# A change to a kernel

A Trainium2 kernel in raw Bass. Each change is traced through the code before it is run; then its result is given, and at the end why.

## The inputs

From the reference program:

~~~python
kernel_name = 'mk_conv_preact_d1_conv_nhwc768_r4_1a7e5a'
~~~

The reference program's inputs, by name, type and shape:

~~~text
x: float32 [2, 16, 32, 192]
L0_conv_wq: float32 [192, 192]
L0_conv_bq: float32 [192]
L0_conv_wk: float32 [192, 192]
L0_conv_bk: float32 [192]
L0_conv_wv: float32 [192, 192]
L0_conv_bv: float32 [192]
L0_conv_wo: float32 [192, 192]
L0_conv_bo: float32 [192]
L0_conv_attn_biases: float32 [12, 2]
L0_conv_ln1_g: float32 [192]
L0_conv_ln1_b: float32 [192]
L0_conv_ln3_g: float32 [192]
L0_conv_ln3_b: float32 [192]
L0_conv_w1: float32 [192, 768]
L0_conv_b1: float32 [768]
L0_conv_w2: float32 [768, 192]
L0_conv_b2: float32 [192]
~~~

## The kernel

This version passes the check below.

~~~python
import concourse.bass as bass
from concourse import mybir
from contextlib import ExitStack
fp32 = mybir.dt.float32
fp32r = mybir.dt.float32r
int32 = mybir.dt.int32
ALU = mybir.AluOpType
ACT = mybir.ActivationFunctionType
AX = mybir.AxisListType
P = 128
B, C, S, D = 2, 16, 32, 192
T = C * S
NT = T // P
NH, HD = 12, 16
F = 768
NF = F // P
GROUPS, GW = 32, D // 32
GJ = 4
NG = NH // GJ
EPS = 1e-5
KA, KB = P, D - P
DQK = 2 * D
ROW_BIAS, ROW_MAX, ROWS = 64, 98, 100
VW = 32
COL = {}
_at = 0
for _name, _n in (("ident", P), ("cos", NT * 4), ("sin", NT * 4), ("nsin", NT * 4), ("g1", 2), ("c1", 2), ("g3", 2), ("c3", 2), ("b1", NF), ("qscale", 1), ("low", 1), ("ca", 1), ("cb", 1), ("ab0", NH), ("ab1", NH)):
    COL[_name] = (_at, _at + _n)
    _at += _n
NSMALL = _at
NW = 3 * D + D + F
NWS = 3 * D + F
NROW = 3 * D + D + D
NPROB = 12
PER = GJ * NT
EXP_LAG = 24
PV_BANK, FILL_BANKS, EXP_BANKS, MAX_BANKS = 0, (1, 2), (3, 4), (5, 6, 7)
def schedule():
    head = [("sum", 0, 0), ("gn", 0, 0), ("centre", 0, 0), ("sum", 0, 1), ("gn", 0, 1), ("var", 0, 0), ("scale", 0, 0)]
    head += [("stats1", 0, t) for t in range(NT)] + [("wbias", 0, 0), ("wsplit", 0, 0), ("wbias", 0, 2)]
    head += [("z1", 0, t) for t in range(NT)] + [("norm1", 0, c) for c in range(2)]
    head += [("sum", 1, 0), ("low1", 0, 0), ("low1", 0, 1), ("wbias", 0, 1), ("gn", 1, 0), ("centre", 1, 0)]
    head += [("proj", 0, 0), ("proj", 0, 1), ("sum", 1, 1), ("proj", 0, 2), ("proj", 0, 3), ("gn", 1, 1)]
    head += [("tr_qk", 0, 0), ("tr_qk", 0, 1), ("var", 1, 0), ("tr_qk", 0, 2)]
    head += [("stack", 0, i) for i in range(4)]
    slots = {}
    def put(k, *steps):
        slots.setdefault(k, []).extend(steps)
    units = NH * NT
    for k in range(B * units):
        b, u = divmod(k, units)
        put(k, ("max", b, u))
        if u % PER == PER - 1:
            put(k, ("split", b, u // PER))
            put(k + 2, ("maxrow", b, u // PER))
        put(EXP_LAG + k, ("exp", b, u))
        put(EXP_LAG + k + 2, ("pv", b, u))
        if u % PER == PER - 1 and k < B * units - 1:
            put(EXP_LAG + k + 5, ("tr_o", b, u // PER))
    fill = [(1, ("stack", 0, 4)), (2, ("stack", 0, 5)), (3, ("stack", 0, 6)), (4, ("stack", 0, 7)),
            (3, ("proj", 0, NT)), (6, ("proj", 0, NT + 1)), (14, ("wsplit", 0, 1)), (0, ("scale", 1, 0)),
            (16, ("norm1", 1, 0)), (17, ("norm1", 1, 1)), (16, ("low1", 1, 0)), (17, ("low1", 1, 1)),
            (36, ("proj", 1, NT)), (39, ("proj", 1, NT + 1))]
    fill += [(7 + t, ("stats1", 1, t)) for t in range(NT)] + [(12 + t, ("z1", 1, t)) for t in range(NT)]
    fill += [(19 + 2 * n, ("proj", 1, n)) for n in range(NT)] + [(29 + 2 * n, ("tr_qk", 1, n)) for n in range(NG)]
    done = EXP_LAG + units
    fill += [(done + 16, ("tr_attn", 0, 0)), (done + 18, ("tr_attn", 0, 1)), (done + 21, ("out", 0, 0)),
             (done + 24, ("out", 0, 1)), (done + 38, ("norm3", 0, 0)), (done + 39, ("low3", 0, 0)),
             (done + 40, ("norm3", 0, 1)), (done + 41, ("low3", 0, 1))]
    fill += [(done + 26 + t, ("stats3", 0, t)) for t in range(NT)] + [(done + 32 + t, ("z3", 0, t)) for t in range(NT)]
    for k, step in fill:
        put(k, step)
    middle = sorted(((k, step) for k in slots for step in slots[k]), key=lambda at: at[0])
    up0, up1 = ([("up", b, n) for n in range(NF)] for b in range(B))
    tail = (up0[:2] + [("tr_o", B - 1, NG - 1)] + up0[2:3] + [("tr_attn", 1, c) for c in range(2)] + up0[3:5]
            + [("out", 1, n) for n in range(2)] + up0[5:] + [("stats3", 1, t) for t in range(NT)]
            + [("z3", 1, t) for t in range(NT)] + [("down", 0, n) for n in range(2)]
            + [("norm3", 1, 0), ("norm3", 1, 1), ("low3", 1, 0), ("low3", 1, 1)] + up1 + [("down", 1, n) for n in range(2)])
    return head, middle, tail
HEAD, SLOTS, TAIL = schedule()
MIDDLE = [step for _, step in SLOTS]
STEPS = HEAD + MIDDLE + TAIL
LATER = {"act": {"norm1": 1, "tr_qk": 1, "maxrow": 1, "pv": 1, "tr_attn": 1, "norm3": 1, "stack": 1},
         "dve": {"proj": 1, "tr_qk": 2, "low1": 2, "low3": 2, "tr_o": 2, "out": 2}}
def order(engine):
    return HEAD + [step for _, step in sorted(SLOTS, key=lambda at: at[0] + LATER[engine].get(at[1][0], 0))] + TAIL
GROUP_LIST = [(b, g) for b in range(B) for g in range(NG)]
FILLING = ("wbias", "gn", "norm1", "norm3", "proj", "tr_qk", "stack", "maxrow", "pv", "tr_o", "tr_attn", "out", "up", "down")
def banks():
    bank, turn, before, last = {}, {}, {}, {}
    for part in (HEAD, MIDDLE, TAIL):
        n = 0
        for step in part:
            kind, b, i = step
            if kind not in FILLING:
                continue
            if kind == "pv" and i % PER:
                for table in (bank, turn):
                    table[step] = table[(kind, b, i - 1)]
                continue
            if part is MIDDLE and kind == "pv":
                k = PV_BANK
            else:
                k = FILL_BANKS[n % 2] if part is MIDDLE else n % 8
                n += 1
            bank[step] = k
            before[step] = last.get(k)
            turn[step] = turn[last[k]] + 1 if k in last else 1
            last[k] = step
    return bank, turn, before
BANK, TURN, BEFORE = banks()
HEAD_LAST = {BANK[s]: s for s in HEAD if s in BANK}
LOAD_AFTER = {}
for _b, _h in ((_b, _h) for _b in range(B) for _h in range(NH) if _b or _h >= GJ):
    _need = [("tr_qk", _b, _h // GJ)]
    if _b:
        _need.append(("exp", 0, PER * (_h // GJ) + PER - GJ + _h % GJ))
    LOAD_AFTER.setdefault(max(_need, key=STEPS.index), []).append((_b, _h))
NTH = {}
for _s in STEPS:
    NTH[_s] = 1 + sum(1 for t in NTH if t[0] == _s[0])
for _s in STEPS:
    if _s[0] == "pv":
        NTH[_s] = NG * _s[1] + _s[2] // PER + 1
def build(nc, x, small, wa, wb, w2, rows, keyrows, out):
    ctx = ExitStack()
    with ctx:
        def sb(name, shape, dt=fp32):
            return ctx.enter_context(nc.sbuf_tensor(name, shape, dt))
        def sem(name):
            return ctx.enter_context(nc.semaphore(name))
        x_sb = sb("x_sb", [P, B, NT, D])
        y_sb = sb("y_sb", [P, B, NT, D])
        small_sb = sb("small_sb", [P, NSMALL])
        wa_sb = sb("wa_sb", [KA, NW])
        wb_sb = sb("wb_sb", [P, NW])
        wa_h = sb("wa_h", [KA, NWS], fp32r)
        wa_l = sb("wa_l", [KA, NWS], fp32r)
        wb_h = sb("wb_h", [P, NWS], fp32r)
        wb_l = sb("wb_l", [P, NWS], fp32r)
        w2_sb = sb("w2_sb", [P, NF, D])
        rows_sb = sb("rows_sb", [P, NROW])
        keyrows_sb = sb("keyrows_sb", [P, T])
        mean_w = sb("mean_w", [P, P])
        squares = sb("squares", [P, NT, D])
        y_out = squares
        sums = sb("sums", [P, GROUPS])
        z_sb = sb("z_sb", [P, NT, D])
        n1 = [sb(f"n1_{k}", [P, T], fp32r) for k in ("high", "low", "rest")]
        n3 = [sb(f"n3_{k}", [P, T], fp32r) for k in ("high", "low", "rest")]
        at_a, at_b = wa_sb[:, 0:T], wb_sb[0:KB, 0:T]
        qk_sb = sb("qk_sb", [P, NT, 2 * NH, HD])
        rot = sb("rot", [P, 2, 2, 2 * NH, 2, 4])
        v_sb = sb("v_sb", [P, B, NT, NH, VW])
        qk_h = sb("qk_h", [P, 3, T], fp32r)
        qk_l = sb("qk_l", [P, 3, T], fp32r)
        q_st = sb("q_st", [P, NH, T], fp32r)
        k_st = sb("k_st", [P, NH, T], fp32r)
        probs = sb("probs", [P, NPROB, T])
        negmax = sb("negmax", [P, NT, GJ])
        negmax_p = sb("negmax_p", [P, NT, 2, GJ])
        maxrow = sb("maxrow", [2 * GJ, T], fp32r)
        o_sb = keyrows_sb
        b1_sb = sb("b1_sb", [P, NF])
        sq = sb("sq", [P, GROUPS])
        rec = sb("rec", [P, NT, GJ])
        spare = qk_sb[:, :, :, :].rearrange("p t h d -> p (t h d)").rearrange("p (a t c) -> p a t c", a=2, t=NT)
        attn, flat = spare[:, 0], spare[:, 1]
        hid_sb = sb("hid_sb", [P, B, NF, T])
        sel = n3[0:2]
        stat_g = sb("stat_g", [P, 2, GROUPS])
        stat = sb("stat", [P, NT, 6])
        mv = sb("mv", [P, NT, 2])
        newton = sb("newton", [P, 2, GROUPS])
        rstd = sb("rstd", [P, NT])
        pool_v = sb("pool_v", [P, GROUPS])
        half = sb("half", [P, GROUPS])
        coef = sb("coef", [P, 4, NH])
        ps = [ctx.enter_context(nc.psum_tensor(f"bank{i}", [P, T], fp32))[:, :] for i in range(8)]
        scr = nc.dram_tensor("qk_scratch", (B, NG, 2 * GJ, 3 * HD, T), fp32, kind="Internal").ap()
        x_in = [sem(f"x_in{b}") for b in range(B)]
        small_in = sem("small_in")
        key_in = sem("key_in")
        w_in = sem("w_in")
        w2_in = sem("w2_in")
        rows_in = sem("rows_in")
        filled = [sem(f"filled{i}") for i in range(8)]
        const_ok = sem("const_ok")
        v_ones = sem("v_ones")
        centred = sem("centred")
        stats_ok = sem("stats_ok")
        rstd_ok = sem("rstd_ok")
        eps_ok = sem("eps_ok")
        squared = sem("squared")
        vars_ok = sem("vars_ok")
        gn_ok = sem("gn_ok")
        z_ok = sem("z_ok")
        n1h_ok = sem("n1h_ok")
        n1l_ok = sem("n1l_ok")
        n3h_ok = sem("n3h_ok")
        n3l_ok = sem("n3l_ok")
        at_ok = sem("at_ok")
        wh_ok = [sem(f"wh_ok{i}") for i in range(2)]
        wl_ok = [sem(f"wl_ok{i}") for i in range(2)]
        w_scaled = sem("w_scaled")
        wbias_ok = sem("wbias_ok")
        summed = sem("summed")
        std_ok = sem("std_ok")
        proj_ok = sem("proj_ok")
        rope_ok = [sem(f"rope_ok{t}") for t in range(NT)]
        h_ok = sem("h_ok")
        l_ok = sem("l_ok")
        scr_ok = [sem(f"scr_ok{c}") for c in range(3)]
        st_ok = [sem(f"st_ok{h}") for h in range(NH)]
        st_const = sem("st_const")
        st_bias = sem("st_bias")
        coef_ok = sem("coef_ok")
        max_filled = sem("max_filled")
        max_ok = sem("max_ok")
        split_ok = sem("split_ok")
        mrow_ok = sem("mrow_ok")
        st_max = [sem(f"st_max{g}") for g in range(NG)]
        exp_filled = sem("exp_filled")
        exp_ok = sem("exp_ok")
        o_ok = sem("o_ok")
        attn_ok = sem("attn_ok")
        flat_ok = sem("flat_ok")
        ybo_ok = sem("ybo_ok")
        xb2_ok = sem("xb2_ok")
        res_ok = sem("res_ok")
        hid_ok = sem("hid_ok")
        out_ok = sem("out_ok")
        stored = sem("stored")
        pool_v_ok = sem("pool_v_ok")
        rot_ok = [sem(f"rot_ok{e}") for e in range(2)]
        sel_ok = sem("sel_ok")
        stacked = sem("stacked")
        pv_used = sem("pv_used")
        dve_chain = sem("dve_chain")
        block = ctx.enter_context(nc.Block())
        read = {"wbias": wbias_ok, "norm1": n1l_ok, "tr_attn": at_ok, "norm3": n3l_ok, "proj": proj_ok, "tr_qk": l_ok, "stack": stacked,
                "maxrow": mrow_ok, "pv": o_ok, "tr_o": attn_ok, "out": flat_ok, "up": hid_ok, "down": out_ok}
        def wait_read(eng, step):
            kind, b, n = step
            if kind == "gn":
                eng.wait_ge((centred, vars_ok)[n], b + 1)
            else:
                eng.wait_ge(read[kind], NTH[step])
        def wait_filled(eng, step):
            eng.wait_ge(filled[BANK[step]], TURN[step])
        def col(name, rows_=slice(None)):
            return small_sb[rows_, COL[name][0]:COL[name][1]]
        def view(ap, *dims):
            return bass.AP(tensor=ap.tensor, offset=ap.offset, ap=[list(ap.ap[0]), *[list(d) for d in dims]])
        def work(step):
            return ps[BANK[step]]
        WRITES = 48
        ROPES = ([(0, 1), (0, 3)], [(0, 0), (0, 2)] + [(1, t) for t in range(NT)])
        def rope(eng, e, b, n):
            times = ROPES[e].index((b, n))
            before = ROPES[e][times - 1] if times else None
            eng.wait_ge(proj_ok, (NT + 2) * b + n + 1)
            low, high = qk_sb[:, n, :, 0:4], qk_sb[:, n, :, 8:12]
            both = view(qk_sb[:, n], [HD, 2 * NH], [HD // 2, 2], [1, 4])
            own, partner = rot[:, e, 0], rot[:, e, 1]
            at = slice(4 * n, 4 * n + 4)
            if before:
                eng.wait_ge(rope_ok[before[1]], before[0] + 1)
            eng.tensor_tensor(own, both, view(col("cos")[:, at], [0, 2 * NH], [0, 2], [1, 4]), ALU.mult)\
               .then_inc(rot_ok[e], 1)
            eng.tensor_tensor(partner[:, :, 0, :], high, view(col("nsin")[:, at], [0, 2 * NH], [1, 4]), ALU.mult)\
               .then_inc(rot_ok[e], 1)
            eng.tensor_tensor(partner[:, :, 1, :], low, view(col("sin")[:, at], [0, 2 * NH], [1, 4]), ALU.mult)\
               .then_inc(rot_ok[e], 1)
            eng.wait_ge(rot_ok[e], 3 * (times + 1))
            eng.tensor_tensor(both, own, partner, ALU.add).then_inc(rope_ok[n], 1)
        def wait_stacks(eng, b, h):
            if b == 0 and h < GJ:
                eng.wait_ge(stacked, 2 * (h + 1))
            else:
                eng.wait_ge(st_ok[h], 32 * (b + (h >= GJ)))
        def wait_pv(eng, i):
            g, u = divmod(i, PER)
            if u == PER - 1:
                wait_filled(eng, ("pv", g // NG, PER * (g % NG) + u))
            else:
                eng.wait_ge(pv_used, (PER - 1) * g + u + 1)
        PIECES = ((0, 3 * D, 0, col("g1")), (4 * D, 4 * D + F, 3 * D, col("g3")))
        def weights_low(eng, which):
            lo, hi, at, gain = PIECES[which]
            for w, high, dst, c in ((wa_sb, wa_h, wa_l, 0), (wb_sb, wb_h, wb_l, 1)):
                eng.wait_ge(wh_ok[which], c + 1)
                eng.scalar_tensor_tensor(out=dst[:, at:at + hi - lo], in0=w[:, lo:hi], scalar=gain[:, c:c + 1],
                                         in1=high[:, at:at + hi - lo].bitcast(fp32),
                                         op0=ALU.mult, op1=ALU.subtract).then_inc(wl_ok[which], 1)
        def scale(eng, b):
            eng.wait_ge(squared, b + 1)
            yv = view(y_sb[:, b], [D, NT], [GW, GROUPS], [1, GW])
            eng.tensor_tensor(yv, yv, view(stat_g[:, 1, :], [0, NT], [1, GROUPS], [0, GW]), ALU.mult)\
               .then_inc(gn_ok, 1)
        @block.sync
        def _(sp):
            tokens = "b (v c) s d -> b (c s) v d"
            xv, ov = x.rearrange(tokens, v=NT), out.rearrange(tokens, v=NT)
            sp.dma_start(x_sb[:, 0], xv[0]).then_inc(x_in[0], 16)
            sp.dma_start(wa_sb[:], wa).then_inc(w_in, 16)
            for half_ in range(2):
                sp.dma_start(wb_sb[KB * half_:KB * (half_ + 1), :], wb).then_inc(w_in, 16)
            sp.dma_start(rows_sb[:], rows.partition_broadcast(P)).then_inc(rows_in, 16)
            sp.dma_start(x_sb[:, 1], xv[1]).then_inc(x_in[1], 16)
            sp.dma_start(keyrows_sb[ROW_BIAS:ROWS, :], keyrows).then_inc(key_in, 16)
            sp.dma_start(w2_sb[:], w2).then_inc(w2_in, 16)
            sp.wait_ge(key_in, 16)
            sp.dma_start(k_st[ROW_BIAS:ROWS, :, :].bitcast(fp32),
                         view(keyrows_sb[ROW_BIAS:ROWS, :], [0, NH], [1, T])).then_inc(st_const, 16)
            def load_head(b, h):
                sp.wait_ge(scr_ok[h // GJ], WRITES * (b + (h >= GJ)))
                if b:
                    sp.wait_ge(exp_ok, PER * (h // GJ) + PER - GJ + h % GJ + 1)
                for st, at, step_, start in ((q_st, h % GJ, 0, 1), (k_st, GJ + h % GJ, 1, 0)):
                    src = scr[b, h // GJ, at, HD * start:HD * (start + 1), :]
                    src = bass.AP(tensor=src.tensor, offset=src.offset, ap=[[step_ * HD * T, 2], [T, 2 * HD], [1, T]])
                    sp.dma_start(st[0:ROW_BIAS, h, :].bitcast(fp32), src).then_inc(st_ok[h], 16)
            for step in STEPS:
                kind, b, n = step
                if kind == "tr_qk" and (b or n):
                    for src, ok, row, first in ((qk_h, h_ok, 1, 0), (qk_l, l_ok, 2, 0), (qk_l, l_ok, 0, GJ)):
                        sp.wait_ge(ok, NG * b + n + 1)
                        sp.dma_start(scr[b, n, first:, HD * row:HD * (row + 1), :],
                                     src[HD * first:P, n, :].bitcast(fp32)).then_inc(scr_ok[n], 16)
                for lb, lh in LOAD_AFTER.get(step, []):
                    load_head(lb, lh)
                if kind == "maxrow":
                    sp.wait_ge(mrow_ok, NG * b + n + 1)
                    for part in range(2):
                        dst = q_st[ROW_MAX + part:ROW_MAX + part + 1, GJ * n:GJ * (n + 1), :].bitcast(fp32)
                        sp.dma_start(dst, maxrow[GJ * part:GJ * (part + 1), :].bitcast(fp32)).then_inc(st_max[n], 16)
                if kind == "down":
                    sp.wait_ge(out_ok, 2 * b + n + 1)
                    sp.dma_start(ov[b][:, 2 * n:2 * n + 2], y_out[:, 2 * n:2 * n + 2, :]).then_inc(stored, 16)
            sp.wait_ge(stored, 16 * 2 * B)
        @block.gpsimd
        def _(pool):
            pool.memset(mean_w[:], 1.0 / (T * GW)).then_inc(const_ok, 1)
            pool.memset(v_sb[:], 1.0).then_inc(v_ones, 1)
            pool.memset(half[:], -0.5).then_inc(eps_ok, 1)
            pool.wait_ge(rows_in, 16)
            pool.wait_ge(eps_ok, 1)
            rstds = 0
            for part in range(2):
                pool.memset(sel[part][:].bitcast(fp32), 0.0).then_inc(sel_ok, 1)
            pool.wait_ge(sel_ok, 2)
            pool.wait_ge(small_in, 16)
            for part, k, first, apart, times in ((0, 0, 0, 2, 2), (1, 0, 1, 2, 2), (0, 1, 1, 1, 2), (1, 1, 0, 3, 2)):
                dst = view(sel[part][:, 64 * k + HD * first:], [2 * 64, GJ], [HD * apart, times], [1, HD])
                src = view(col("ident")[:, GJ * HD * k:], [HD, GJ], [0, times], [1, HD])
                pool.tensor_copy(dst, src).then_inc(sel_ok, 1)
            def rsqrt(dst, var, n):
                v = pool_v[:, 0:n]
                pool.tensor_scalar(v, var, EPS, None, ALU.add).then_inc(pool_v_ok, 1)
                pool.wait_ge(pool_v_ok, rstds + 1)
                pool.tensor_tensor(dst, v, half[:, 0:n], ALU.pow).then_inc(rstd_ok, 1)
                pool.wait_ge(rstd_ok, rstds + 1)
            for step in STEPS:
                kind, b, n = step
                if step == ("var", 1, 0):
                    pool.wait_ge(vars_ok, b + 1)
                    rsqrt(stat_g[:, 1, :], stat_g[:, 0, :], GROUPS)
                    rstds += 1
                if step == ("scale", 1, 0):
                    scale(pool, b)
                if step == ("wsplit", 0, 1):
                    lo, hi, at, gain = PIECES[1]
                    pool.wait_ge(wbias_ok, 3)
                    for c, (w, high, dst) in enumerate(((wa_sb, wa_h, wa_l), (wb_sb, wb_h, wb_l))):
                        pool.wait_ge(wh_ok[1], c + 1)
                        pool.tensor_scalar(w[:, lo:hi], w[:, lo:hi], gain[:, c:c + 1], None, ALU.mult)\
                            .then_inc(w_scaled, 1)
                        pool.wait_ge(w_scaled, c + 1)
                        pool.tensor_tensor(dst[:, at:at + hi - lo], w[:, lo:hi], high[:, at:at + hi - lo].bitcast(fp32),
                                           ALU.subtract).then_inc(wl_ok[1], 1)
                if kind == "proj" and (b, n) in ROPES[1]:
                    rope(pool, 1, b, n)
                if kind in ("stats1", "stats3") and n == NT - 1:
                    pool.wait_ge(stats_ok, b + 1 + (B if kind == "stats3" else 0))
                    rsqrt(rstd[:], mv[:, :, 1], NT)
                    rstds += 1
                if step in (("norm1", 1, 1), ("tr_qk", 1, NG - 1)):
                    b = int(kind == "tr_qk")
                    pool.wait_ge(centred, b + 1)
                    b2r = view(rows_sb[:, NROW - D:NROW], [0, NT], [1, D])
                    pool.tensor_tensor(x_sb[:, b], x_sb[:, b], b2r, ALU.add).then_inc(xb2_ok, 1)
                    pool.wait_ge(z_ok, NT * (b + 1))
                    bor = view(rows_sb[:, 3 * D:4 * D], [0, NT], [1, D])
                    pool.tensor_tensor(y_sb[:, b], y_sb[:, b], bor, ALU.add).then_inc(ybo_ok, 1)
                if kind == "z3" and n == 0:
                    pool.wait_ge(flat_ok, 2 * b + 2)
                    pool.wait_ge(xb2_ok, b + 1)
                    pool.tensor_tensor(x_sb[:, b], flat, x_sb[:, b], ALU.add).then_inc(res_ok, 1)
        @block.scalar
        def _(act):
            act.dma_start(small_sb[:], small).then_inc(small_in, 16)
            def weights_high(which):
                act.wait_ge(small_in, 16)
                lo, hi, at, gain = PIECES[which]
                for w, dst, c in ((wa_sb, wa_h, 0), (wb_sb, wb_h, 1)):
                    act.activation(dst[:, at:at + hi - lo], w[:, lo:hi], ACT.Copy, scale=gain[:, c:c + 1])\
                       .then_inc(wh_ok[which], 1)
            act.wait_ge(const_ok, 1)
            act.activation(sq[:, 0:1], mean_w[:, 0:1], ACT.Sqrt).then_inc(std_ok, 1)
            exps = 0
            for step in order("act"):
                kind, b, n = step
                if kind == "centre":
                    act.wait_ge(centred, b + 1)
                    if b:
                        act.wait_ge(summed, 2)
                    act.activation(squares[:], y_sb[:, b], ACT.Square).then_inc(squared, 1)
                if step == ("var", 0, 0):
                    act.wait_ge(vars_ok, 1)
                    act.wait_ge(std_ok, 1)
                    act.activation(sq[:], newton[:, 0, :], ACT.Sqrt).then_inc(std_ok, 1)
                    act.wait_ge(w_in, 48)
                    weights_high(0)
                bias_heads = range(GJ) if step == ("wbias", 0, 2) else range(GJ + 2 * n, GJ + 2 * n + 2) if kind == "proj" and b == 0 and n < NT else ()
                if bias_heads:
                    act.wait_ge(coef_ok, 1)
                    act.wait_ge(key_in, 16)
                    for h in bias_heads:
                        act.activation(q_st[ROW_BIAS:ROW_MAX, h, :], keyrows_sb[ROW_BIAS:ROW_MAX, :], ACT.Copy,
                                       scale=coef[ROW_BIAS:ROW_MAX, 3, h:h + 1]).then_inc(st_bias, 1)
                if step == ("wsplit", 0, 1):
                    weights_high(1)
                if kind in ("norm1", "norm3"):
                    wait_filled(act, step)
                    if b:
                        wait_filled(act, ("proj", 0, NT + 1) if kind == "norm1" else ("up", 0, NF - 1))
                    elif kind == "norm3":
                        wait_filled(act, ("stack", 0, 2 * GJ - 1))
                    m, dst = ((KA, (n1, n3)[kind == "norm3"][0]), (KB, (n1, n3)[kind == "norm3"][2]))[n]
                    act.activation(dst[0:m, :], work(step)[0:m, :], ACT.Copy)\
                       .then_inc(n1h_ok if kind == "norm1" else n3h_ok, 1)
                if kind == "tr_qk":
                    wait_filled(act, step)
                    if b and n:
                        act.wait_ge(scr_ok[n], WRITES)
                    elif b:
                        wait_filled(act, ("stack", 0, 2 * GJ - 1))
                    act.activation(qk_h[:, n, :], work(step), ACT.Copy, scale=col("qscale")).then_inc(h_ok, 1)
                if kind == "stack":
                    wait_filled(act, step)
                    act.activation((q_st, k_st)[n % 2][0:ROW_BIAS, n // 2, :], work(step)[0:ROW_BIAS, :], ACT.Copy)\
                       .then_inc(stacked, 1)
                if kind == "maxrow":
                    wait_filled(act, step)
                    if NTH[step] > 1:
                        pb, pg = GROUP_LIST[NTH[step] - 2]
                        act.wait_ge(st_max[pg], 32 * (pb + 1))
                    act.activation(maxrow[:], work(step)[0:2 * GJ, :], ACT.Copy).then_inc(mrow_ok, 1)
                if kind == "exp":
                    if exps >= NPROB:
                        wait_pv(act, exps - NPROB)
                    act.wait_ge(exp_filled, exps + 1)
                    act.activation(probs[:, exps % NPROB, :], ps[EXP_BANKS[exps % len(EXP_BANKS)]], ACT.Exp).then_inc(exp_ok, 1)
                    exps += 1
                if kind == "pv" and n % PER == PER - 1:
                    wait_filled(act, step)
                    if NTH[step] > 1:
                        wait_filled(act, ("tr_o", *GROUP_LIST[NTH[step] - 2]))
                    act.wait_ge(st_const, 16)
                    act.activation(o_sb[:], work(step), ACT.Copy).then_inc(o_ok, 1)
                if kind == "tr_attn":
                    wait_filled(act, step)
                    if b:
                        wait_filled(act, ("out", 0, 1))
                    m, dst = ((KA, at_a), (KB, at_b))[n]
                    act.wait_ge(wl_ok[0], 2)
                    act.wait_ge(wbias_ok, 2)
                    act.activation(dst, work(step)[0:m, :], ACT.Copy).then_inc(at_ok, 1)
                if kind == "up":
                    wait_filled(act, step)
                    act.wait_ge(wbias_ok, 3)
                    act.activation(hid_sb[:, b, n, :], work(step), ACT.Gelu, bias=b1_sb[:, n:n + 1]).then_inc(hid_ok, 1)
        @block.tensor
        def _(pe):
            ident = col("ident")
            def turn(step, src, m, ok=None, count=0):
                for t in range(NT):
                    if ok is rope_ok:
                        pe.wait_ge(rope_ok[t], count + 1)
                    elif ok is not None:
                        pe.wait_ge(ok, count + t + 1)
                    mm = pe.transpose(work(step)[0:m, P * t:P * (t + 1)], src(t), ident)
                return mm
            def contract(dst, left, right):
                pairs = ((0, 0), (0, 1), (1, 0), (2, 2), (2, 3))
                for k, (i, j) in enumerate(pairs):
                    mm = pe.matmul(dst, left(i), right(j), start=(k == 0), stop=(k == len(pairs) - 1))
                return mm
            def weights(lo, hi):
                return lambda j: (wa_h, wa_l, wb_h, wb_l)[j][:, lo:hi]
            def tile(t):
                return slice(P * t, P * (t + 1))
            pe.wait_ge(const_ok, 1)
            maxs = exps = 0
            for step in STEPS:
                kind, b, n = step
                if kind in FILLING:
                    if BEFORE.get(step):
                        wait_read(pe, BEFORE[step])
                    if step in TAIL and BANK[step] in EXP_BANKS + MAX_BANKS:
                        pe.wait_ge(exp_ok if BANK[step] in EXP_BANKS else max_ok, NT * NH * B)
                    w = work(step)
                if kind == "wbias":
                    pe.wait_ge(small_in, 16)
                    pe.wait_ge(w_in, 48)
                    parts = ((0, wa_sb, KA), (1, wb_sb, KB))
                    lo, hi = ((0, DQK), (DQK, 3 * D), (0, 0))[n]
                    for c, wt, m in parts if n < 2 else ():
                        mm = pe.matmul(w[:, 0:hi - lo], view(col("c1", slice(0, m))[:, c:c + 1], [0, P]),
                                       wt[0:m, lo:hi], start=(c == 0), stop=(c == 1))
                    for j in range(NF if n == 2 else 0):
                        for c, wt, m in parts:
                            mm = pe.matmul(w[:, j:j + 1], wt[0:m, 4 * D + P * j:4 * D + P * (j + 1)],
                                           col("c3", slice(0, m))[:, c:c + 1], start=(c == 0), stop=(c == 1))
                if kind == "gn":
                    pe.wait_ge(summed, 2 * b + n + 1)
                    mm = pe.matmul(w[:, 0:GROUPS], mean_w[:], sums[:], start=True, stop=True)
                if kind in ("norm1", "norm3"):
                    if n == 0:
                        pe.wait_ge(small_in, 16)
                    lo, hi = ((0, KA), (KA, D))[n]
                    mm = turn(step, lambda t: z_sb[:, t, lo:hi], hi - lo, z_ok, NT * (b + (B if kind == "norm3" else 0)))
                if kind == "proj":
                    pe.wait_ge(n1h_ok, 2 * b + 2)
                    pe.wait_ge(n1l_ok, 2 * b + 2)
                    pe.wait_ge(wh_ok[0], 2)
                    pe.wait_ge(wl_ok[0], 2)
                    if n < NT:
                        mm = contract(w[:, 0:DQK], lambda i: n1[i][:, tile(n)], weights(0, DQK))
                    else:
                        for k in range(2):
                            mm = contract(w[:, D * k:D * (k + 1)], lambda i: n1[i][:, tile(2 * (n - NT) + k)],
                                          weights(DQK, 3 * D))
                if kind == "stack":
                    pe.wait_ge(sel_ok, 6)
                    pe.wait_ge(l_ok, 1)
                    for part, src in enumerate((qk_h, qk_l)):
                        mm = pe.matmul(w[0:ROW_BIAS, :], sel[part][:, 64 * n:64 * (n + 1)], src[:, 0, :],
                                       start=(part == 0), stop=(part == 1))
                if kind == "tr_qk":
                    mm = turn(step, lambda t: view(qk_sb[:, t, 2 * GJ * n, :], [1, P]), P, rope_ok, b)
                if kind == "maxrow":
                    pe.wait_ge(split_ok, NTH[step])
                    mm = turn(step, lambda t: negmax_p[:, t].rearrange("p a j -> p (a j)"), 2 * GJ)
                if kind == "max":
                    h, t = divmod(n, NT)
                    wait_stacks(pe, b, h)
                    pe.wait_ge(st_const, 16)
                    pe.wait_ge(st_bias, h + 1)
                    bank = MAX_BANKS[maxs % len(MAX_BANKS)]
                    if maxs >= len(MAX_BANKS):
                        pe.wait_ge(max_ok, maxs + 1 - len(MAX_BANKS))
                    elif bank in HEAD_LAST:
                        wait_read(pe, HEAD_LAST[bank])
                    pe.matmul(ps[bank], q_st[0:ROW_MAX, h, tile(t)], k_st[0:ROW_MAX, h, :],
                              start=True, stop=True).then_inc(max_filled, 1)
                    maxs += 1
                if kind == "exp":
                    t, h = n % PER // GJ, n // PER * GJ + n % GJ
                    pe.wait_ge(st_max[h // GJ], 32 * (b + 1))
                    bank = EXP_BANKS[exps % len(EXP_BANKS)]
                    if exps >= len(EXP_BANKS):
                        pe.wait_ge(exp_ok, exps + 1 - len(EXP_BANKS))
                    elif bank in HEAD_LAST:
                        wait_read(pe, HEAD_LAST[bank])
                    pe.matmul(ps[bank], k_st[0:ROWS, h, tile(t)], q_st[0:ROWS, h, :],
                              start=True, stop=True).then_inc(exp_filled, 1)
                    exps += 1
                if kind == "pv":
                    t, j = divmod(n % PER, GJ)
                    i = NH * NT * b + n
                    if n % PER == 0:
                        pe.wait_ge(proj_ok, (NT + 2) * (b + 1))
                    pe.wait_ge(exp_ok, i + 1)
                    mm = pe.matmul(w[VW * j:VW * (j + 1), :], v_sb[:, b, t, n // PER * GJ + j, :], probs[:, i % NPROB, :],
                                   start=(t == 0), stop=(t == NT - 1), tile_position=(0, VW * j))
                if kind == "tr_o":
                    pe.wait_ge(o_ok, NTH[step])
                    mm = turn(step, lambda t: o_sb[:, tile(t)], P)
                if kind == "tr_attn":
                    pe.wait_ge(attn_ok, NG * (b + 1))
                    lo, hi = ((0, KA), (KA, D))[n]
                    mm = turn(step, lambda t: attn[:, t, lo:hi], hi - lo)
                if kind == "out":
                    pe.wait_ge(at_ok, 2 * (b + 1))
                    for k in range(2):
                        pe.matmul(w[:, D * k:D * (k + 1)], at_a[:, tile(2 * n + k)], wa_sb[:, 3 * D:4 * D],
                                  start=True, stop=False)
                        mm = pe.matmul(w[:, D * k:D * (k + 1)], at_b[:, tile(2 * n + k)], wb_sb[0:KB, 3 * D:4 * D],
                                       start=False, stop=True)
                if kind == "up":
                    pe.wait_ge(n3h_ok, 2 * (b + 1))
                    pe.wait_ge(n3l_ok, 2 * (b + 1))
                    pe.wait_ge(wh_ok[1], 2)
                    pe.wait_ge(wl_ok[1], 2)
                    lo = 3 * D + P * n
                    pairs = ((0, 0), (1, 0), (0, 1), (2, 2), (3, 2))
                    for k, (i, j) in enumerate(pairs):
                        mm = pe.matmul(w, weights(lo, lo + P)(i), n3[j][:], start=(k == 0), stop=(k == len(pairs) - 1))
                if kind == "down":
                    pe.wait_ge(w2_in, 16)
                    pe.wait_ge(hid_ok, NF * (b + 1))
                    for k in range(2):
                        for f in range(NF):
                            mm = pe.matmul(w[:, D * k:D * (k + 1)], hid_sb[:, b, f, tile(2 * n + k)], w2_sb[:, f, :],
                                           start=(f == 0), stop=(f == NF - 1))
                if kind == "pv" and n % PER < PER - 1:
                    mm.then_inc(pv_used, 1)
                elif kind in FILLING:
                    mm.then_inc(filled[BANK[step]], 1)
        @block.vector
        def _(dve):
            links = [0]
            def link(ins):
                links[0] += 1
                ins.then_inc(dve_chain, 1)
                dve.wait_ge(dve_chain, links[0])
            def sum_groups(src, count):
                dve.wait_ge(*count)
                dve.tensor_reduce(sums[:], view(src, [GW, GROUPS], [D, NT], [1, GW]), AX.XY, ALU.add).then_inc(summed, 1)
            def stats(src, t):
                dve.bn_stats(stat[:, t, :], src[:, t, :]).then_inc(dve_chain, 1)
                links[0] += 1
                if t == NT - 1:
                    dve.wait_ge(dve_chain, links[0])
                    for k in range(NT):
                        dve.bn_aggr(mv[:, k, :], stat[:, k, :])\
                           .then_inc(*((stats_ok, 1) if k == NT - 1 else (dve_chain, 1)))
                    links[0] += NT - 1
            def normed(src, t, count):
                dve.wait_ge(rstd_ok, count)
                dve.tensor_scalar(z_sb[:, t, :], src[:, t, :], mv[:, t, 0:1], rstd[:, t:t + 1],
                                  ALU.subtract, ALU.mult).then_inc(z_ok, 1)
            def coefficients():
                dve.wait_ge(small_in, 16)
                r = slice(ROW_BIAS, ROW_MAX)
                link(dve.tensor_scalar(coef[r, 0, :], col("ab0", r), col("ca", r), None, ALU.mult))
                link(dve.scalar_tensor_tensor(out=coef[r, 1, :], in0=col("ab1", r), scalar=col("cb", r),
                                              in1=coef[r, 0, :], op0=ALU.mult, op1=ALU.add))
                link(dve.tensor_copy(coef[r, 2, :].bitcast(fp32r), coef[r, 1, :]))
                link(dve.tensor_scalar(coef[r, 0, :], coef[r, 2, :], col("low", r), None, ALU.mult))
                dve.tensor_tensor(coef[r, 3, :], coef[r, 1, :], coef[r, 0, :], ALU.subtract).then_inc(coef_ok, 1)
            maxs = 0
            for step in order("dve"):
                kind, b, n = step
                if kind == "sum" and n == 0:
                    if b:
                        wait_filled(dve, ("gn", 0, 1))
                    sum_groups(x_sb[:, b], (x_in[b], 16))
                if kind == "centre":
                    wait_filled(dve, ("gn", b, 0))
                    dve.tensor_tensor(y_sb[:, b], view(x_sb[:, b], [D, NT], [GW, GROUPS], [1, GW]),
                                      view(work(("gn", b, 0)), [0, NT], [1, GROUPS], [0, GW]), ALU.subtract)\
                       .then_inc(centred, 1)
                    if b == 0:
                        coefficients()
                if kind == "sum" and n == 1:
                    wait_filled(dve, ("gn", b, 0))
                    sum_groups(squares[:], (squared, b + 1))
                if kind == "var":
                    var_step = ("gn", b, 1)
                    wait_filled(dve, var_step)
                    if b:
                        dve.tensor_copy(stat_g[:, 0, :], work(var_step)[:, 0:GROUPS]).then_inc(vars_ok, 1)
                    else:
                        v, t, r = newton[:, 0, :], newton[:, 1, :], stat_g[:, 1, :]
                        dve.tensor_scalar(v, work(var_step)[:, 0:GROUPS], EPS, None, ALU.add).then_inc(vars_ok, 1)
                        dve.wait_ge(std_ok, 2)
                        link(dve.reciprocal(r, sq[:]))
                        link(dve.tensor_tensor(t, r, r, ALU.mult))
                        dve.wait_ge(vars_ok, 1)
                        link(dve.scalar_tensor_tensor(out=t, in0=t, scalar=-0.5, in1=v, op0=ALU.mult, op1=ALU.mult))
                        link(dve.scalar_tensor_tensor(out=r, in0=t, scalar=1.5, in1=r, op0=ALU.add, op1=ALU.mult))
                if step == ("scale", 0, 0):
                    scale(dve, b)
                if kind == "stats1":
                    dve.wait_ge(gn_ok, b + 1)
                    stats(y_sb[:, b], n)
                if kind == "wbias" and n == 0:
                    dve.wait_ge(rows_in, 16)
                    wait_filled(dve, step)
                    dve.tensor_tensor(rows_sb[:, 0:DQK], rows_sb[:, 0:DQK], work(step)[:, 0:DQK], ALU.add)\
                       .then_inc(wbias_ok, 1)
                if kind == "wbias" and n == 2:
                    wait_filled(dve, step)
                    dve.tensor_tensor(b1_sb[:], col("b1"), work(step)[:, 0:NF], ALU.add).then_inc(wbias_ok, 1)
                if kind == "wbias" and n == 1:
                    wait_filled(dve, step)
                    dve.tensor_tensor(rows_sb[:, DQK:3 * D], rows_sb[:, DQK:3 * D], work(step)[:, 0:D], ALU.add)\
                       .then_inc(wbias_ok, 1)
                if step == ("wsplit", 0, 0):
                    weights_low(dve, 0)
                if kind in ("low1", "low3"):
                    full = work((kind.replace("low", "norm"), b, n))
                    dve.wait_ge(n1h_ok if kind == "low1" else n3h_ok, 2 * b + n + 1)
                    dst = n1 if kind == "low1" else n3
                    if n == 0:
                        ins = dve.tensor_tensor(dst[1][:], full, dst[0][:].bitcast(fp32), ALU.subtract)
                    else:
                        ins = dve.tensor_tensor(dst[2][KB:P, :], full[0:KB, :], dst[2][0:KB, :].bitcast(fp32),
                                                ALU.subtract)
                    ins.then_inc(n1l_ok if kind == "low1" else n3l_ok, 1)
                if kind == "z1":
                    if b:
                        wait_filled(dve, ("norm1", 0, 1))
                    normed(y_sb[:, b], n, 1 + 2 * b)
                if kind == "stats3":
                    dve.wait_ge(flat_ok, 2 * b + 2)
                    stats(flat, n)
                if kind == "z3":
                    wait_filled(dve, ("norm1", 1, 1) if b == 0 else ("norm3", 0, 1))
                    normed(flat, n, 4 + b)
                if kind == "proj":
                    wait_filled(dve, step)
                    dve.wait_ge(wbias_ok, 1)
                    if n < NT:
                        if b:
                            wait_filled(dve, ("tr_qk", b - 1, 2))
                        dve.tensor_tensor(qk_sb[:, n].rearrange("p h d -> p (h d)"), work(step)[:, 0:DQK],
                                          rows_sb[:, 0:DQK], ALU.add).then_inc(proj_ok, 1)
                        if (b, n) in ROPES[0]:
                            rope(dve, 0, b, n)
                    else:
                        dve.wait_ge(v_ones, 1)
                        dve.wait_ge(wbias_ok, 2)
                        t = 2 * (n - NT)
                        dve.tensor_tensor(v_sb[:, b, t:t + 2, :, 0:HD], view(work(step), [D, 2], [HD, NH], [1, HD]),
                                          view(rows_sb[:, DQK:3 * D], [0, 2], [HD, NH], [1, HD]), ALU.add)\
                           .then_inc(proj_ok, 1)
                if kind == "tr_qk":
                    dve.wait_ge(h_ok, NG * b + n + 1)
                    if b and n:
                        dve.wait_ge(scr_ok[n], WRITES)
                    elif b:
                        wait_filled(dve, ("stack", 0, 2 * GJ - 1))
                    dve.scalar_tensor_tensor(out=qk_l[:, n, :], in0=work(step), scalar=col("qscale"),
                                             in1=qk_h[:, n, :].bitcast(fp32), op0=ALU.mult, op1=ALU.subtract)\
                       .then_inc(l_ok, 1)
                if kind == "max":
                    h, t = divmod(n, NT)
                    if n % (GJ * NT) == 0 and maxs:
                        dve.wait_ge(split_ok, NG * b + h // GJ)
                    maxs += 1
                    dve.wait_ge(max_filled, maxs)
                    dve.tensor_reduce(negmax[:, t, h % GJ:h % GJ + 1], ps[MAX_BANKS[(maxs - 1) % len(MAX_BANKS)]], AX.X, ALU.max,
                                      negate=True).then_inc(max_ok, 1)
                if kind == "split":
                    dve.wait_ge(max_ok, maxs)
                    if NTH[step] > 1:
                        wait_filled(dve, ("maxrow", *GROUP_LIST[NTH[step] - 2]))
                    link(dve.tensor_copy(negmax_p[:, :, 0, :].bitcast(fp32r), negmax[:]))
                    dve.tensor_tensor(negmax_p[:, :, 1, :], negmax[:], negmax_p[:, :, 0, :], ALU.subtract)\
                       .then_inc(split_ok, 1)
                if kind == "tr_o":
                    wait_filled(dve, step)
                    if n == 0:
                        wait_filled(dve, ("tr_attn", 0, 1) if b else ("tr_qk", 1, NG - 1))
                    link(dve.reciprocal(rec[:], view(work(step)[:, HD:HD + 1], [P, NT], [VW, GJ])))
                    dve.tensor_tensor(view(attn[:, :, 64 * n:64 * (n + 1)], [D, NT], [HD, GJ], [1, HD]),
                                      view(work(step), [P, NT], [VW, GJ], [1, HD]),
                                      view(rec[:], [GJ, NT], [1, GJ], [0, HD]), ALU.mult).then_inc(attn_ok, 1)
                if kind == "out":
                    wait_filled(dve, step)
                    dve.wait_ge(ybo_ok, b + 1)
                    if b and n == 0:
                        dve.wait_ge(res_ok, b)
                    dve.tensor_tensor(flat[:, 2 * n:2 * n + 2, :], view(work(step), [D, 2], [1, D]),
                                      y_sb[:, b, 2 * n:2 * n + 2, :], ALU.add).then_inc(flat_ok, 1)
                if kind == "down":
                    wait_filled(dve, step)
                    dve.wait_ge(res_ok, b + 1)
                    if b:
                        dve.wait_ge(stored, 16 * 2 * b)
                    dve.tensor_tensor(y_out[:, 2 * n:2 * n + 2, :], view(work(step), [D, 2], [1, D]),
                                      x_sb[:, b, 2 * n:2 * n + 2, :], ALU.add).then_inc(out_ok, 1)
def kernel(**inputs):
    import numpy as np
    import concourse.bacc as bacc
    from concourse.bass_utils import run_bass_kernel_spmd as run
    p = {k.removeprefix("L0_conv_"): np.asarray(v) for k, v in inputs.items()}
    f = np.float32
    def chunks(v):
        a = np.zeros((P, 2), f)
        a[:, 0] = v[:KA]
        a[:, 1] = np.tile(v[KA:], 2)
        return a
    fraction = f(2.0) * np.arange(4, dtype=f) / f(HD)
    angles = np.arange(T, dtype=f)[:, None] / (f(10000.0) ** fraction).astype(f)[None, :]
    table = {"cos": np.cos(angles), "sin": np.sin(angles), "nsin": -np.sin(angles)}
    table = {k: v.astype(f).reshape(NT, P, 4).transpose(1, 0, 2).reshape(P, NT * 4) for k, v in table.items()}
    row = np.arange(P)
    low = ((row >= ROW_BIAS + C) & (row < ROW_BIAS + 2 * C)) | (row == ROW_BIAS + 2 * C + 1)
    is_b1 = row >= ROW_BIAS + 2 * C
    small = np.concatenate([
        np.eye(P, dtype=f), table["cos"], table["sin"], table["nsin"], chunks(p["ln1_g"]), chunks(p["ln1_b"]),
        chunks(p["ln3_g"]), chunks(p["ln3_b"]), p["b1"].reshape(NF, P).T,
        np.where(row < GJ * HD, f(HD ** -0.5), f(1))[:, None], low.astype(f)[:, None],
        np.where(is_b1, 0, 1).astype(f)[:, None], np.where(is_b1, 1, -1).astype(f)[:, None],
        np.broadcast_to(p["attn_biases"][:, 0], (P, NH)), np.broadcast_to(p["attn_biases"][:, 1], (P, NH))], axis=1)
    def turns(q, k):
        both = np.stack([a.reshape(-1, NG, GJ * HD) for a in (q, k)], axis=2)
        return both.reshape(*q.shape[:-1], 2 * D)
    w = np.concatenate([turns(p["wq"], p["wk"]), p["wv"], p["wo"], p["w1"]], axis=1)
    onehot = (np.arange(C)[:, None] == np.arange(T)[None, :] // S).astype(f)
    arrays = {
        "x": p["x"], "small": small, "wa": w[:KA], "wb": w[KA:],
        "w2": p["w2"].reshape(NF, P, D).transpose(1, 0, 2),
        "rows": np.concatenate([turns(p["bq"], p["bk"]), p["bv"], p["bo"], p["b2"]]),
        "keyrows": np.concatenate([onehot, onehot, np.ones((ROWS - ROW_BIAS - 2 * C, T), f)]),
    }
    nc = bacc.Bacc("TRN2", target_bir_lowering=False, num_devices=1)
    arrays = {f"in_{k}": np.ascontiguousarray(v) for k, v in arrays.items()}
    args = [nc.dram_tensor(k, v.shape, fp32, kind="ExternalInput").ap() for k, v in arrays.items()]
    out = nc.dram_tensor("out_0", (B, C, S, D), fp32, kind="ExternalOutput").ap()
    build(nc, *args, out)
    return run(nc, [arrays], core_ids=[0]).results[0]["out_0"]
~~~

## The check

Each version is built for the chip and then run in the instruction-level simulator with its race detector on. The run must end, and the outputs must be finite and agree with the reference within bounds. A version can fail by a data race, a semaphore race, a deadlock, NaN or inf, wrong values, a read of memory that it has not written, or a refusal by the build. The simulator fills memory that was never written with NaN and refuses most reads of bytes that still belong to an earlier tile.

## Change 1, to the kernel above

~~~diff
--- before.py
+++ after.py
@@ -34,7 +34,7 @@
 NPROB = 12
 PER = GJ * NT
 EXP_LAG = 24
-PV_BANK, FILL_BANKS, EXP_BANKS, MAX_BANKS = 0, (1, 2), (3, 4), (5, 6, 7)
+WORK_BANKS, EXP_BANKS, MAX_BANKS = (0, 1), (2, 3, 4), (5, 6, 7)
 def schedule():
     head = [("sum", 0, 0), ("gn", 0, 0), ("centre", 0, 0), ("sum", 0, 1), ("gn", 0, 1), ("var", 0, 0), ("scale", 0, 0)]
     head += [("stats1", 0, t) for t in range(NT)] + [("wbias", 0, 0), ("wsplit", 0, 0), ("wbias", 0, 2)]
@@ -54,7 +54,8 @@
             put(k, ("split", b, u // PER))
             put(k + 2, ("maxrow", b, u // PER))
         put(EXP_LAG + k, ("exp", b, u))
-        put(EXP_LAG + k + 2, ("pv", b, u))
+        if u % GJ == GJ - 1:
+            put(EXP_LAG + k + 2, *(("pv", b, u - GJ + 1 + j) for j in range(GJ)))
         if u % PER == PER - 1 and k < B * units - 1:
             put(EXP_LAG + k + 5, ("tr_o", b, u // PER))
     fill = [(1, ("stack", 0, 4)), (2, ("stack", 0, 5)), (3, ("stack", 0, 6)), (4, ("stack", 0, 7)),
@@ -80,36 +81,54 @@
 HEAD, SLOTS, TAIL = schedule()
 MIDDLE = [step for _, step in SLOTS]
 STEPS = HEAD + MIDDLE + TAIL
-LATER = {"act": {"norm1": 1, "tr_qk": 1, "maxrow": 1, "pv": 1, "tr_attn": 1, "norm3": 1, "stack": 1},
-         "dve": {"proj": 1, "tr_qk": 2, "low1": 2, "low3": 2, "tr_o": 2, "out": 2}}
-def order(engine):
-    return HEAD + [step for _, step in sorted(SLOTS, key=lambda at: at[0] + LATER[engine].get(at[1][0], 0))] + TAIL
 GROUP_LIST = [(b, g) for b in range(B) for g in range(NG)]
 FILLING = ("wbias", "gn", "norm1", "norm3", "proj", "tr_qk", "stack", "maxrow", "pv", "tr_o", "tr_attn", "out", "up", "down")
 def banks():
-    bank, turn, before, last = {}, {}, {}, {}
-    for part in (HEAD, MIDDLE, TAIL):
-        n = 0
-        for step in part:
-            kind, b, i = step
-            if kind not in FILLING:
-                continue
-            if kind == "pv" and i % PER:
-                for table in (bank, turn):
-                    table[step] = table[(kind, b, i - 1)]
-                continue
-            if part is MIDDLE and kind == "pv":
-                k = PV_BANK
-            else:
-                k = FILL_BANKS[n % 2] if part is MIDDLE else n % 8
-                n += 1
-            bank[step] = k
-            before[step] = last.get(k)
-            turn[step] = turn[last[k]] + 1 if k in last else 1
-            last[k] = step
-    return bank, turn, before
-BANK, TURN, BEFORE = banks()
-HEAD_LAST = {BANK[s]: s for s in HEAD if s in BANK}
+    bank, turn, before, last, given = {}, {}, {}, {}, {}
+    free, n = tuple(range(8)), 0
+    after_max = STEPS.index(("max", B - 1, NH * NT - 1))
+    for at, step in enumerate(STEPS):
+        kind, b, i = step
+        if step == MIDDLE[0]:
+            free = WORK_BANKS + EXP_BANKS
+            given |= {k: last.get(k) for k in MAX_BANKS}
+        elif step == ("exp", 0, 0):
+            free = WORK_BANKS[1:]
+            given |= {k: last.get(k) for k in EXP_BANKS}
+        elif at == after_max + 1:
+            free = free + MAX_BANKS
+        elif step == TAIL[0]:
+            free = tuple(range(8))
+        if kind not in FILLING:
+            continue
+        if kind == "pv" and i % PER:
+            for table in (bank, turn):
+                table[step] = table[(kind, b, i - 1)]
+            continue
+        if kind == "pv":
+            group = NG * b + i // PER
+            k = WORK_BANKS[group % 2]
+            free = WORK_BANKS[(group + 1) % 2:][:1] + tuple(f for f in free if f not in WORK_BANKS)
+        else:
+            k = free[n % len(free)]
+            n += 1
+        bank[step] = k
+        before[step] = last.get(k)
+        turn[step] = turn[last[k]] + 1 if k in last else 1
+        last[k] = step
+    return bank, turn, before, given, set(STEPS[after_max:])
+BANK, TURN, BEFORE, GIVEN, AFTER_MAX = banks()
+LATER = {"act": {"norm1": 1, "tr_qk": 1, "maxrow": 1, "pv": 1, "tr_attn": 1, "norm3": 1, "stack": 1},
+         "dve": {"proj": 1, "tr_qk": 2, "low1": 2, "low3": 2, "tr_o": 2, "out": 2}}
+SLOT_OF = {step: k for k, step in SLOTS}
+NEXT = {before: step for step, before in BEFORE.items()}
+def order(engine):
+    def at(slot_step):
+        slot, step = slot_step
+        product = (step[0].replace("low", "norm"), *step[1:])
+        limit = SLOT_OF.get(NEXT.get(product), slot + 9)
+        return max(slot, min(slot + LATER[engine].get(step[0], 0), limit))
+    return HEAD + [step for _, step in sorted(SLOTS, key=at)] + TAIL
 LOAD_AFTER = {}
 for _b, _h in ((_b, _h) for _b in range(B) for _h in range(NH) if _b or _h >= GJ):
     _need = [("tr_qk", _b, _h // GJ)]
@@ -508,7 +527,7 @@
                 if kind in FILLING:
                     if BEFORE.get(step):
                         wait_read(pe, BEFORE[step])
-                    if step in TAIL and BANK[step] in EXP_BANKS + MAX_BANKS:
+                    if step in AFTER_MAX and BANK[step] in EXP_BANKS + MAX_BANKS:
                         pe.wait_ge(exp_ok if BANK[step] in EXP_BANKS else max_ok, NT * NH * B)
                     w = work(step)
                 if kind == "wbias":
@@ -561,8 +580,8 @@
                     bank = MAX_BANKS[maxs % len(MAX_BANKS)]
                     if maxs >= len(MAX_BANKS):
                         pe.wait_ge(max_ok, maxs + 1 - len(MAX_BANKS))
-                    elif bank in HEAD_LAST:
-                        wait_read(pe, HEAD_LAST[bank])
+                    elif GIVEN[bank]:
+                        wait_read(pe, GIVEN[bank])
                     pe.matmul(ps[bank], q_st[0:ROW_MAX, h, tile(t)], k_st[0:ROW_MAX, h, :],
                               start=True, stop=True).then_inc(max_filled, 1)
                     maxs += 1
@@ -572,8 +591,8 @@
                     bank = EXP_BANKS[exps % len(EXP_BANKS)]
                     if exps >= len(EXP_BANKS):
                         pe.wait_ge(exp_ok, exps + 1 - len(EXP_BANKS))
-                    elif bank in HEAD_LAST:
-                        wait_read(pe, HEAD_LAST[bank])
+                    elif GIVEN[bank]:
+                        wait_read(pe, GIVEN[bank])
                     pe.matmul(ps[bank], k_st[0:ROWS, h, tile(t)], q_st[0:ROWS, h, :],
                               start=True, stop=True).then_inc(exp_filled, 1)
                     exps += 1
~~~

### Trace

1. Diff, in order.
   - Bank constants: work (0,1), exp (2,3,4), max (5,6,7).
   - `schedule`: pv is put in fours, at the slot of the last of the four plus 2.
   - `banks()`: the free list changes over time, the pv bank alternates, and it returns `GIVEN` and `AFTER_MAX`. `HEAD_LAST` goes.
   - `order()`: a consumer's delay is capped by the slot of the next fill of its bank.
   - PE: the `AFTER_MAX` test, and `GIVEN[bank]` for the first max and exp products.

2. Names. `PV_BANK` and `FILL_BANKS` were used only in `banks()`. Both uses of `HEAD_LAST` are replaced. `given` is filled for 5,6,7 at `MIDDLE[0]` = ("max",0,0) and for 2,3,4 at ("exp",0,0), so `GIVEN[bank]` never misses. `NEXT` may hold a key None, but `product` is never None, and a missing product falls through to `slot + 9`. No name is left undefined.

3. Head. Free is 0..7, with 20 fills. The last in banks 5,6,7 are tr_qk(0,0..2), and stack 0..3 take banks 0..3. The first three max products wait on l_ok for those. Head order is the same on all engines.

4. Middle before exp, n=20, five banks: stack4→0 (slot 1), stack5→1 (2), stack6→2 and proj(0,4)→3 (3), stack7→4 (4), proj(0,5)→0 (6), norm1(1,0)→1 (16), maxrow(0,0)→2 and norm1(1,1)→3 (17), proj(1,0)→4 (19), proj(1,1)→0 (21), proj(1,2)→1 (23). Exp(0,0) is the first step of slot 24.

5. Could the first exps deadlock, since `NEXT` does not cover them? `GIVEN` is bank 2 maxrow(0,0), 3 norm1(1,1), 4 proj(1,0). Their readers run at keys 18 (ACT), 19 (DVE low1) and 20 (DVE). All precede slot 24, and nothing before them on those queues needs an exp product.

6. One fill bank now remains: free=(1,). proj(1,3) is at 25, after proj(1,2), whose DVE read has key 24. tr_qk(1,0) at 29 waits for proj(1,3), key 26. tr_qk(1,1) at 31 waits on l_ok of tr_qk(1,0). DVE key would be 31 and the limit is 31. The sort is stable and its original slot is 29, so it stands before max 31. No cycle.

7. Slot 33 is the tightest: pv(0,4..7), exp 9, maxrow(0,1), max 33, tr_qk(1,2), the two fills both in bank 1. PE's maxrow waits for l_ok of tr_qk(1,1): DVE key capped to 33, ahead of max 33, and its h_ok comes from ACT key 32. PE's tr_qk(1,2) waits for mrow_ok 2: `limit` is 33, so ACT does maxrow at 33, after exp 9, which PE has already issued. ACT also waits for `st_max[0]`, sent by SP at slot 17. Without the cap this could block; with it there is progress.

8. pv group turnover. Group 0 sits in bank 0 and waits for the read of proj(1,1). Its last products are at slot 41, the ACT copy is at key 42, and tr_o(0,0) at 44 goes to bank 1 after proj(1,5) (slot 39, read 40). Group 1's first pv is k=19, slot 45, bank 1, and waits on attn_ok 1. DVE tr_o would be key 46, capped to 45, and stands before max 45. PE is inside pv at slot 45, having issued max 44. This closes.

9. Next fills: free=(0,), maxrow(0,2) at 49 waits on o_ok 1 through `NTH[("pv",0,0)]`=1. tr_o(0,1) at 60 precedes pv(0,32) at 61, DVE key 61. maxrow(1,0) at 65 is in bank 1; tr_o(0,2) at 76 precedes pv(1,0) at 77. maxrow(1,1) 81, tr_attn 88 and 90, tr_o(1,0) 92 are all in bank 0, then pv(1,16) at 93, DVE key 93. tr_attn reads have ACT keys 89 and 91. out(0,0) at 93 goes to bank 1 after o_ok 4, ACT key 90.

10. After the last max (slot 95) free is (1,5,6,7), n=49. out(0,1)→5, maxrow(1,2)→6, tr_o(1,1)→7. `step in AFTER_MAX` makes PE wait for max_ok 96. DVE reaches max 96 at key 95; what precedes it is out(0,0), whose product is issued at 93. pv(1,32) at 109 takes bank 1 and waits on flat_ok 1. norm3(0,0)→0 waits for o_ok 5 (last pv slot 105, copy 106); norm3(0,1)→5 waits for flat_ok of out(0,1). The exp banks return only in the tail.

11. Are half-finished pv sums disturbed? While a group is open, `free` excludes its bank. The four j go to partitions 32j: the Trainium skill's PSUM page measures the bit clearing per bank and quadrant, so `start` at t=0 for one j leaves the others' bits alone. The order of u is unchanged.

12. Three exp banks: product e waits for exp_ok ≥ e-2, so exp e-3 has read the bank. ACT reads `EXP_BANKS[exps % 3]`, the same index. Products 0,1,2 use `GIVEN`.

13. Probs ring. ACT exp e waits for pv e-12. In the worst case that pv is put with its four at slot 24+(e-9)+2, that is, 24+e-7, before exp e at 24+e. Each of the four waits for exp_ok of its own exp, the last of them issued two slots earlier. `pv_used` target 15g+u+1 follows issue order; u=15 uses `filled`. Each exp thus overwrites a slot already read, with no cycle.

14. o_sb: ACT waits for the previous tr_o's fill. attn aliases qk_sb: tr_o(0,0) waits for filled tr_qk(1,2), issued last of the three. tr_o(1,0) waits for tr_attn(0,1). TURN values come from the same table, and PE alone increments `filled`.

15. SP walks `STEPS`. Loads for batch 1 wait for exp_ok of an exp already passed in `STEPS`; maxrow sends precede the exps needing them by several slots (33 against 40, 65 against 72). ACT waits on an SP send behind such a load only after it has issued that load's exp.

16. Tail: n=54, so up(0,0)→6, up(0,1)→7, tr_o(1,2)→0, up(0,2)→1 after o_ok 6, tr_attn→2,3, up→4,5. Banks 2..7 wait for exp_ok or max_ok 96. Ring distance is eight with identical orders, and norm3 to low3 spans fewer than eight fills.

17. Weighing. The riskiest places are the single fill bank at slots 31 to 45 and the work bank changing hands; `min(slot + LATER..., limit)` with the stable sort closes the deadlock, and `wait_read(pe, BEFORE[step])` closes the race. Max banks reused before the tail are closed by `AFTER_MAX`. No fault was found, so the forecast is a pass.

Verdict before the run: it passes the check (chance of passing: 90 in 100).

### Result

The version passed the check.

## Why change 1 passed

A near version deadlocked:

~~~text
DeadlockException: Deadlock detected!
simulate(): machine quiescent with 9 timeline(s) still parked — deadlock:
  Core 0: PE waits for DVE, DVE waits for PE.
  Core 0: PE is stuck at I-1408 (EventSemaphore, just before kernel.py:598): attn_ok (Sem173) is 0 and must be >= 1. DVE I-2688 (TensorTensor, kernel.py:782) would add 1, but comes 3 instructions after I-2683, where DVE is stuck; 5 more instructions would add to it.
  Core 0: DVE is stuck at I-2683 (TensorReduce, kernel.py:768): max_filled (Sem163) is 45 and must be >= 46. PE I-1423 (Matmult, kernel.py:578) would add 1, but comes 9 instructions after I-1408, where PE is stuck; 50 more instructions would add to it.
[cut]
~~~

From that version to this one:

~~~diff
--- before.py
+++ after.py
@@ -82,8 +82,4 @@
 MIDDLE = [step for _, step in SLOTS]
 STEPS = HEAD + MIDDLE + TAIL
-LATER = {"act": {"norm1": 1, "tr_qk": 1, "maxrow": 1, "pv": 1, "tr_attn": 1, "norm3": 1, "stack": 1},
-         "dve": {"proj": 1, "tr_qk": 2, "low1": 2, "low3": 2, "tr_o": 2, "out": 2}}
-def order(engine):
-    return HEAD + [step for _, step in sorted(SLOTS, key=lambda at: at[0] + LATER[engine].get(at[1][0], 0))] + TAIL
 GROUP_LIST = [(b, g) for b in range(B) for g in range(NG)]
 FILLING = ("wbias", "gn", "norm1", "norm3", "proj", "tr_qk", "stack", "maxrow", "pv", "tr_o", "tr_attn", "out", "up", "down")
@@ -123,4 +119,15 @@
     return bank, turn, before, given, set(STEPS[after_max:])
 BANK, TURN, BEFORE, GIVEN, AFTER_MAX = banks()
+LATER = {"act": {"norm1": 1, "tr_qk": 1, "maxrow": 1, "pv": 1, "tr_attn": 1, "norm3": 1, "stack": 1},
+         "dve": {"proj": 1, "tr_qk": 2, "low1": 2, "low3": 2, "tr_o": 2, "out": 2}}
+SLOT_OF = {step: k for k, step in SLOTS}
+NEXT = {before: step for step, before in BEFORE.items()}
+def order(engine):
+    def at(slot_step):
+        slot, step = slot_step
+        product = (step[0].replace("low", "norm"), *step[1:])
+        limit = SLOT_OF.get(NEXT.get(product), slot + 9)
+        return max(slot, min(slot + LATER[engine].get(step[0], 0), limit))
+    return HEAD + [step for _, step in sorted(SLOTS, key=at)] + TAIL
 LOAD_AFTER = {}
 for _b, _h in ((_b, _h) for _b in range(B) for _h in range(NH) if _b or _h >= GJ):
~~~

The schedule could most easily break where a pv group takes over a work bank that was the fill bank. ("tr_o",0,0), slot 44, fills bank 1. ("pv",0,16), slot 45, takes bank 1 and first runs `wait_read(pe, BEFORE[step])`, that is, attn_ok ≥ 1. In slot 45 of `STEPS` it stands before max product 45 (counted from 0).

In the near version DVE's `order` gave tr_o the key 44 + 2 = 46, behind the reduce of max 45. That reduce needs max_filled 46, which PE issues after the pv group. The message shows this pair: PE at attn_ok 0 of 1, DVE at max_filled 45 of 46, and the TensorTensor that would raise attn_ok behind it on DVE.

Here `limit = SLOT_OF.get(NEXT.get(product), slot + 9)` is 45, since `NEXT` maps that tr_o to pv(0,16). `min(...)` gives key 45. The stable sort keeps the slot-44 step ahead of max 45, so DVE frees the bank from products PE has already issued.

The rule comes from the code and the message: a bank's reader must not queue behind work whose product PE issues only after refilling that bank. The original kernel was protected by a pv bank of its own and two alternating fill banks.

The trace in hindsight. Step 8 decided it: "DVE tr_o would be key 46, capped to 45, and stands before max 45", exactly the pair in the near version's message. Step 7 is false in "Without the cap this could block". DVE's tr_qk(1,1) has key 31 + 2 = 33 uncapped, equal to the limit. ACT's maxrow at 34 would still precede exp 10 and needs only a product already issued. The near run also got past slot 33, reaching max_filled 45. The other slots, banks and semaphore counts recount correctly, including n = 49 after the last max and n = 54 at the tail. The pass settles in the simulator the bank handovers and the 12-slot probs ring; a chip run is not run.

To carry over. When PSUM banks are regrouped so that a bank is refilled sooner, compare each delayed reader's place on its own engine with the refill's place on PE, including order within one slot. A reader placed behind a consumer of a product issued after that refill closes a cycle.
